# A change to a kernel

A Trainium2 kernel in raw Bass. Each change is traced through the code before it is run; then its result is given, and at the end why.

## The inputs

From the reference program:

~~~python
kernel_name = 'mk_macaron_d1_jaxref_r8_813a41'
~~~

The reference program's inputs, by name, type and shape:

~~~text
L0_attn_x: float32 [16, 512, 128]
L0_attn_Wq: float32 [128, 128]
L0_attn_bq: float32 [128]
L0_attn_Wk: float32 [128, 128]
L0_attn_bk: float32 [128]
L0_attn_Wv: float32 [128, 128]
L0_attn_bv: float32 [128]
L0_attn_Wo: float32 [128, 128]
L0_attn_bo: float32 [128]
L0_attn_head_mask: float32 [16]
L0_ffn_gate_w: float32 [8, 128]
L0_ffn_w_gate: float32 [8, 128, 176]
L0_ffn_w_up: float32 [8, 128, 176]
L0_ffn_w_down: float32 [8, 176, 128]
L0_ffn_sw_gate: float32 [128, 352]
L0_ffn_sw_up: float32 [128, 352]
L0_ffn_sw_down: float32 [352, 128]
~~~

## The kernel

This version passes the check below. Parts that the changes do not touch are left out, as marked.

~~~python
import concourse.bass as bass
from concourse import mybir
from contextlib import ExitStack
F32 = mybir.dt.float32
F32R = mybir.dt.float32r
BF16 = mybir.dt.bfloat16
ALU = mybir.AluOpType
ACT = mybir.ActivationFunctionType
AX = mybir.AxisListType
P = 128
D = 128
E, F, FS = 8, 176, 352
ROUTED, HID = E * F, E * F + FS
TILES = -(-HID // P)
RTILES = ROUTED // P
S = 512
NT = S // P
NB = 16
HEAD = 4
PARTS = 3
# ... lines 21 to 24 left out
PRODUCTS = ((0, 0), (0, 1), (1, 0))
# ... lines 26 to 30 left out
X_USES = ("m1", "o3", "norm", "out", "m2", "o0", "v", "x", "m3", "o1", "q", "k", "m0", "o2")
EPS = 1e-5
# ... lines 33 to 37 left out
class Turn:
    def __init__(self, j, k):
        self.j, self.k, self.par = j, k, k % 2
    def count(self, per, more=0):
        const = self.k * per + more
        return const if isinstance(self.j, int) else self.j * (2 * per) + const
    def half(self, per, more=0):
        const = (self.k // 2) * per + more
        return const if isinstance(self.j, int) else self.j * per + const
    def step(self, n):
        return Turn(self.j, self.k + n)
    def of(self, dram):
        return dram[self.k] if isinstance(self.j, int) else dram[self.j * 2 + self.k]
def need(eng, sem, value):
    if isinstance(value, int) and value <= 0:
        return
    eng.wait_ge(sem, value)
# ... lines 55 to 62 left out
def setup(nc, dram, w):
    with ExitStack() as ctx:
        sb = lambda name, shape: ctx.enter_context(nc.sbuf_tensor(name, shape, F32))
        sem = lambda name: ctx.enter_context(nc.semaphore(name))
        gate, up = sb("gate_full", [P, HID]), sb("up_full", [P, HID])
# ... lines 68 to 74 stand in the diff
        pool_filled = sem("pool_filled")
        block = ctx.enter_context(nc.Block())
        full_rows = HID // P * P
        last = width(TILES - 1)
        splits = [(gate_loaded, 32, gate[:], w.gate[0][:], w.gate[1][:]),
                  (up_loaded, 32, up[:], w.up[0][:], w.up[1][:]),
                  (down_loaded, 48, down[:, 0:TILES - 1, :], w.down[0][:, 0:TILES - 1, :], w.down[1][:, 0:TILES - 1, :]),
                  (down_loaded, 48, down[0:last, TILES - 1, :], w.down[0][0:last, TILES - 1, :],
                   w.down[1][0:last, TILES - 1, :]),
                  (qk_loaded, 32, wq[:], w.wq[0][:], w.wq[1][:]),
                  (qk_loaded, 32, wk[:], w.wk[0][:], w.wk[1][:])]
        @block.sync
# ... lines 87 to 94 stand in the diff
            sp.dma_start(w.gate_w[:], dram["gate_w_t"]).then_inc(attn_loaded, 16)
            sp.dma_start(w.rank[:], dram["rank"]).then_inc(attn_loaded, 16)
            sp.dma_start(w.wv[:], dram["wv_t"]).then_inc(attn_loaded, 16)
            sp.dma_start(wo[:], dram["wo_t"]).then_inc(attn_loaded, 16)
            sp.dma_start(mask_rows[:], dram["head_mask"].rearrange("(p a) -> p a", a=1)).then_inc(attn_loaded, 16)
            sp.dma_start(w.bq[:], dram["bq"].rearrange("(p a) -> p a", a=1)).then_inc(attn_loaded, 16)
            sp.dma_start(w.bk[:], dram["bk"].rearrange("(p a) -> p a", a=1)).then_inc(attn_loaded, 16)
            for dst, name in ((w.bv, "bv"), (w.bo, "bo")):
                sp.dma_start(dst[:], dram[name].rearrange("(a n) -> a n", a=1)
                             .to_broadcast([P, dram[name].shape[0]])).then_inc(attn_loaded, 16)
            sp.wait_ge(attn_loaded, 16 * 9)
# ... lines 106 to 112 stand in the diff
                          ).then_inc(down_loaded, 16)
            act.dma_start(down[0:last, TILES - 1, :], dram["sw_down"][full_rows - ROUTED:FS, :]
                          ).then_inc(down_loaded, 16)
            act.dma_start(w.ident[:], dram["identity"]).then_inc(consts_loaded, 16)
            act.dma_start(selector[:], dram["selector"]).then_inc(consts_loaded, 16)
            for loaded, value, full, high, _ in splits:
                act.wait_ge(loaded, value)
                nc.scalar.activation(high, full, ACT.Copy).then_inc(high_done, 1)
# ... lines 121 to 128 left out
        def _(dve):
            nc.vector.memset(w.minus_half[:], -0.5)
            nc.vector.memset(w.selector[:], 0.0).then_inc(selector_cleared, 1)
            for n, (_, _, full, high, low) in enumerate(splits):
                dve.wait_ge(high_done, n + 1)
                nc.vector.tensor_tensor(low, full, high.bitcast(F32), ALU.subtract).then_inc(low_done, 1)
# ... lines 135 to 142 left out
class NormBuffers:
    def __init__(self, sb):
        self.stats = sb("stats", [P, NT, 6])
        self.mean_sum, self.mean_diff, self.m2 = sb("mean_sum", [P, NT]), sb("mean_diff", [P, NT]), sb("m2", [P, NT])
        self.mean, self.diff2, self.var_within = sb("mean", [P, NT]), sb("diff2", [P, NT]), sb("var_within", [P, NT])
        self.var_eps, self.rstd = sb("var_eps", [P, NT]), sb("rstd", [P, NT])
def normalisation(nc, dve, x_in, xn, n, x_in_loaded, stats_done, var_ready, rstd_ready, normed, xn_turned):
    V = nc.vector
    STEPS = 3
    def norm_stats(b):
        dve.wait_ge(x_in_loaded[b.par], b.half(16, 16))
        for t in range(NT):
            last = V.bn_stats(n.stats[:, t, :], x_in[b.par][:, t, :])
        last.then_inc(stats_done, 1)
    def norm_var(b):
        even_mean, even_m2, odd_mean, odd_m2 = (n.stats[:, :, i] for i in (1, 2, 4, 5))
        dve.wait_ge(stats_done, b.count(STEPS, 1))
        V.tensor_tensor(n.mean_sum[:], even_mean, odd_mean, ALU.add)
        V.tensor_tensor(n.mean_diff[:], even_mean, odd_mean, ALU.subtract)
        V.tensor_tensor(n.m2[:], even_m2, odd_m2, ALU.add).then_inc(stats_done, 1)
        dve.wait_ge(stats_done, b.count(STEPS, 2))
        V.tensor_scalar(n.mean[:], n.mean_sum[:], 0.5, None, ALU.mult)
        V.scalar_tensor_tensor(n.diff2[:], n.mean_diff[:], 0.25, n.mean_diff[:], ALU.mult, ALU.mult)
        V.tensor_scalar(n.var_within[:], n.m2[:], 1.0 / D, EPS, ALU.mult, ALU.add).then_inc(stats_done, 1)
        dve.wait_ge(stats_done, b.count(STEPS, 3))
        need(dve, rstd_ready, b.count(1))
        V.tensor_tensor(n.var_eps[:], n.diff2[:], n.var_within[:], ALU.add).then_inc(var_ready, 1)
    def norm_apply(b):
        dve.wait_ge(rstd_ready, b.count(1, 1))
        need(dve, xn_turned, b.count(1))
        for t in range(NT):
            last = V.tensor_scalar(xn[:, t, :], x_in[b.par][:, t, :], n.mean[:, t:t + 1],
                                   n.rstd[:, t:t + 1], ALU.subtract, ALU.mult)
        last.then_inc(normed, 1)
    return norm_stats, norm_var, norm_apply
def statistics(nc, dve, x_in, n, x_in_loaded, stats_done, var_ready, applied, steps_applied):
    V = nc.vector
    STEPS = 3
    def norm_stats(b):
        dve.wait_ge(x_in_loaded[b.par], b.half(16, 16))
        for t in range(NT):
            last = V.bn_stats(n.stats[:, t, :], x_in[b.par][:, t, :])
        last.then_inc(stats_done, 1)
    def norm_var(b):
        even_mean, even_m2, odd_mean, odd_m2 = (n.stats[:, :, i] for i in (1, 2, 4, 5))
        dve.wait_ge(stats_done, b.count(STEPS, 1))
        V.tensor_tensor(n.mean_sum[:], even_mean, odd_mean, ALU.add)
        V.tensor_tensor(n.mean_diff[:], even_mean, odd_mean, ALU.subtract)
        V.tensor_tensor(n.m2[:], even_m2, odd_m2, ALU.add).then_inc(stats_done, 1)
        dve.wait_ge(stats_done, b.count(STEPS, 2))
        need(dve, applied, b.count(steps_applied))
        V.tensor_scalar(n.mean[:], n.mean_sum[:], 0.5, None, ALU.mult)
        V.scalar_tensor_tensor(n.diff2[:], n.mean_diff[:], 0.25, n.mean_diff[:], ALU.mult, ALU.mult)
        V.tensor_scalar(n.var_within[:], n.m2[:], 1.0 / D, EPS, ALU.mult, ALU.add).then_inc(stats_done, 1)
        dve.wait_ge(stats_done, b.count(STEPS, 3))
        V.tensor_tensor(n.var_eps[:], n.diff2[:], n.var_within[:], ALU.add).then_inc(var_ready, 1)
    return norm_stats, norm_var
# ... lines 200 to 205 stand in the diff
        sem = lambda n: ctx.enter_context(nc.semaphore(f"{name}_{n}"))
        pair = lambda make, n, *a: [make(f"{n}{i}", *a) for i in range(2)]
# ... lines 208 to 224 stand in the diff
        hid_high = [sb(f"hid_high{i}", [P, S], F32R) for i in range(RING)]
        hid_low = [sb(f"hid_low{i}", [P, S], F32R) for i in range(RING)]
        yt = sb("yt", [P, S])
        p_gate, p_up = pair(pb, "p_gate"), pair(pb, "p_up")
        p_spread = pb("p_spread")
        p_y = pair(pb, "p_y")
        p_prep = pb("p_prep")
# ... lines 232 to 237 stand in the diff
        route_step = sem("route_step")
        combine_turned, combine_copied = sem("combine_turned"), sem("combine_copied")
        gate_ready, up_ready, spread_ready = sem("gate_ready"), sem("up_ready"), sem("spread_ready")
        silu_ready, gated_ready, weighted_ready = sem("silu_ready"), sem("gated_ready"), sem("weighted_ready")
        high_ready, low_ready, down_done = sem("high_ready"), sem("low_ready"), sem("down_done")
        y_copied, y_turned, out_ready = sem("y_copied"), sem("y_turned"), sem("out_ready")
        ROUTE_PARTS = (2, 3, 3, 3, 4, 3, 4, 4)
# ... lines 245 to 250 stand in the diff
        @block.sync
        def _(sp):
            def load_in(b):
# ... lines 254 to 261 stand in the diff
                    store(b.step(-1))
            def store(b):
# ... lines 264 to 269 stand in the diff
                sp.wait_ge(stored[par], 16 * NB // 2)
        @block.tensor
        def _(pe):
            def three(out, weights, high, low, start, stop):
                nc.tensor.matmul(out, weights[0], high, start=start, stop=False)
                nc.tensor.matmul(out, weights[1], high, start=False, stop=False)
# ... lines 276 to 295 stand in the diff
            def gate_up(b, f):
                n, cols = width(f), slice(f * P, f * P + width(f))
                need(pe, silu_ready, b.count(TILES, f - 1))
                three(p_gate[f % 2][0:n, :], [g[:, cols] for g in w.gate], xt_high[b.par][:], xt_low[b.par][:],
                      True, True).then_inc(gate_ready, 1)
# ... lines 301 to 311 stand in the diff
                pe.wait_ge(low_ready, b.count(TILES, f + 1))
                if f == 0:
                    need(pe, out_ready, b.count(1, -1))
                three(p_y[b.par][:], [d[0:n, f, :] for d in w.down], hid_high[s][0:n, :], hid_low[s][0:n, :],
                      f == 0, f == TILES - 1).then_inc(down_done, 1)
            def final_transpose(b):
                pe.wait_ge(y_copied, b.count(1, 1))
                for t in range(NT):
                    last = nc.tensor.transpose(p_y[b.par][:, t * P:(t + 1) * P], yt[:, t * P:(t + 1) * P], w.ident[:])
                last.then_inc(y_turned, 1)
            def batch(b, first, last):
# ... lines 323 to 348 stand in the diff
                down(end, f)
# ... lines 350 to 372 stand in the diff
                need(act, gated_ready, b.count(TILES, f - 1))
                nc.scalar.activation(silu[f % 2][0:n, :], p_gate[f % 2][0:n, :], ACT.Silu).then_inc(silu_ready, 1)
            def high_tile(b, f):
                n, s = width(f), slot(b, f)
                if f < RTILES:
                    act.wait_ge(weighted_ready, b.count(RTILES, f + 1))
                else:
                    act.wait_ge(gated_ready, b.count(TILES, f + 1))
                need(act, down_done, b.count(TILES, f + 1 - RING))
                nc.scalar.activation(hid_high[s][0:n, :], hidden[s][0:n, :], ACT.Copy).then_inc(high_ready, 1)
            def y_copy(b):
                act.wait_ge(down_done, b.count(TILES, TILES))
                need(act, y_turned, b.count(1))
                nc.scalar.activation(yt[:], p_y[b.par][:], ACT.Copy).then_inc(y_copied, 1)
# ... lines 387 to 422 stand in the diff
                pool.wait_ge(high_ready, b.count(TILES, f + 1))
                nc.gpsimd.tensor_tensor(hid_low[s][0:n, :], hidden[s][0:n, :],
                                        hid_high[s][0:n, :].bitcast(F32), ALU.subtract).then_inc(low_ready, 1)
            def batch(b, first, last):
                for f in range(TILES):
                    if f > 0:
# ... lines 429 to 480 stand in the diff
                                                ALU.add, ALU.mult))
                    step(V.tensor_reduce(one["total"][:], small["exps"][:], AX.X, ALU.add))
                if part == 5:
                    step(V.reciprocal(one["total_inv"][:], one["total"][:]))
# ... lines 485 to 488 left out
                if part == 6:
                    step(V.tensor_reduce(one["sum2"][:], small["picked"][:], AX.X, ALU.add))
                    step(V.tensor_scalar(one["sum2_eps"][:], one["sum2"][:], TOPK_EPS, None, ALU.add))
                    step(V.reciprocal(one["sum2_inv"][:], one["sum2_eps"][:]))
# ... lines 493 to 499 stand in the diff
                    step(V.tensor_tensor(parts[2], rest[:], parts[1], ALU.subtract))
            def gated_tile(b, f):
                n, s = width(f), slot(b, f)
                dve.wait_ge(silu_ready, b.count(TILES, f + 1))
                dve.wait_ge(up_ready, b.count(TILES, f + 1))
                if f < RTILES:
                    out = gated[f % 2]
                else:
                    need(dve, low_ready, b.count(TILES, f + 1 - RING))
                    out = hidden[s]
# ... lines 510 to 516 stand in the diff
                dve.wait_ge(y_turned, b.count(1, 1))
                dve.wait_ge(x_res_loaded[b.par], b.half(16, 16))
                need(dve, stored[b.par], b.half(16))
                V.scalar_tensor_tensor(x_out[b.par][:], p_y[b.par][:].rearrange("p (t d) -> p t d", d=D), 0.5,
                                       x_res[b.par][:], ALU.mult, ALU.add).then_inc(out_ready, 1)
            def batch(b, first, last):
                for f in range(TILES):
                    if 0 < f <= RTILES:
                        weighted_tile(b, f - 1)
# ... lines 526 to 544 stand in the diff
            residual(Turn(0, NB - 1))
def attention(nc, w, src, dst):
    UNITS = NQ * NT
    AHEAD = 8
# ... lines 549 to 553 left out
    with ExitStack() as ctx:
        sb = lambda n, shape, dt=F32: ctx.enter_context(nc.sbuf_tensor(f"attn_{n}", shape, dt))
        pb = lambda n, shape=(P, S): ctx.enter_context(nc.psum_tensor(f"attn_{n}", list(shape), F32))
        sem = lambda n: ctx.enter_context(nc.semaphore(f"attn_{n}"))
        pair = lambda make, n, *a: [make(f"{n}{i}", *a) for i in range(2)]
        x_in = pair(sb, "x_in", [P, NT, D])
# ... lines 560 to 562 left out
        centred, xn = sb("centred", [P, NT, D]), sb("xn", [P, NT, D])
        xt, xt_high, xt_low = sb("xt", [P, S]), sb("xt_high", [P, S], F32R), sb("xt_low", [P, S], F32R)
        norm = NormBuffers(sb)
# ... lines 566 to 581 left out
        x_in_loaded, x_res_loaded, stored = pair(sem, "x_in_loaded"), pair(sem, "x_res_loaded"), pair(sem, "stored")
        stats_done, var_ready, norm_step = sem("stats_done"), sem("var_ready"), sem("norm_step")
        xt_high_ready, xt_low_ready = sem("xt_high_ready"), sem("xt_low_ready")
        high_ready, low_ready = ({o: sem(f"{o}_{n}_ready") for o in "qk"} for n in ("high", "low"))
        packed = pair(sem, "packed")
        max_tile, max_read, max_split = sem("max_tile"), sem("max_read"), sem("max_split")
        max_packed = pair(sem, "max_packed")
        exp_tile, exp_ready, pv_done = sem("exp_tile"), sem("exp_ready"), sem("pv_done")
        o_copied, sums_inverted = sem("o_copied"), sem("sums_inverted")
        x_bank_filled, x_bank_drained = sem("x_bank_filled"), sem("x_bank_drained")
        bias_ready = sem("bias_ready")
# ... lines 593 to 599 left out
        def uses(b, name):
            at = X_USES.index(name)
# ... lines 602 to 605 left out
        def _(sp):
            def load_in(b):
                need(sp, norm_step, b.count(NORM_STEPS, -NORM_STEPS))
                sp.dma_start(x_in[b.par][:], b.of(src_b)).then_inc(x_in_loaded[b.par], 16)
# ... lines 610 to 615 left out
            def pack_block(b, o, c):
                part = PRODUCTS[c][o == "k"]
# ... lines 618 to 649 left out
            begin, end = Turn(0, 0), Turn(0, NB - 1)
# ... lines 651 to 661 left out
        def _(pe):
# ... lines 663 to 790 left out
            begin, end = Turn(0, 0), Turn(0, NB - 1)
# ... lines 792 to 810 left out
        def _(act):
# ... lines 812 to 837 left out
            def copy_o(b, g, turned):
                act.wait_ge(pv_done, b.count(UNITS, (g + 1) * NT))
                need(act, x_bank_filled, turned)
                nc.scalar.activation(o_raw[g % 2][:], p_o[:], ACT.Copy).then_inc(o_copied, 1)
            def copy_ot(n):
                act.wait_ge(x_bank_filled, n + 1)
                nc.scalar.activation(ot[:], p_x[:], ACT.Copy).then_inc(x_bank_drained, 1)
# ... lines 845 to 883 left out
            begin, end = Turn(0, 0), Turn(0, NB - 1)
            for n in range(2):
                b, at = begin.step(n), (0, 4)[n]
# ... lines 887 to 897 left out
        def _(pool):
            G = nc.gpsimd
            def normalise_x(b, turned):
                per_row = lambda a: a[:].unsqueeze(2).to_broadcast([P, NT, D])
# ... lines 902 to 908 stand in the diff
            def x_rest(b):
                pool.wait_ge(xt_high_ready, b.count(1, 1))
                G.tensor_tensor(xt_low[:], xt[:], xt_high[:].bitcast(F32), ALU.subtract).then_inc(xt_low_ready, 1)
            def operand_low(b, o):
# ... lines 913 to 915 left out
            def split_max(b, g, turned):
# ... lines 917 to 919 left out
                G.tensor_tensor(out[:, :, 0, :], neg_max[g % 2][:], w.zeros[:], ALU.add).then_inc(max_split, 1)
# ... lines 921 to 923 left out
            def add_bias(b, drained):
                pool.wait_ge(x_res_loaded[b.par], b.half(16, 16))
                need(pool, x_bank_drained, drained)
                G.tensor_tensor(x_bias[:], x_res[b.par][:], w.bo[:].unsqueeze(1).to_broadcast([P, NT, D]),
                                ALU.add).then_inc(bias_ready, 1)
# ... lines 929 to 943 left out
            begin = Turn(0, 0)
# ... lines 945 to 953 left out
        def _(dve):
            V = nc.vector
            norm_stats, norm_var = statistics(nc, dve, x_in, norm, x_in_loaded, stats_done, var_ready,
# ... lines 957 to 966 left out
            def copy_values(b, n):
                dve.wait_ge(x_bank_filled, n + 1)
                need(dve, pv_done, b.count(UNITS, -UNITS))
                V.tensor_tensor(values[b.par][:, :, :, 0:HD],
                                p_x[:].rearrange("p (t h d) -> p t h d", t=NT, d=HD),
                                w.bv[:].rearrange("p (h d) -> p h d", d=HD).unsqueeze(1)
                                .to_broadcast([P, NT, HEADS, HD]), ALU.add).then_inc(x_bank_drained, 1)
            def normalise(b, g, n):
# ... lines 975 to 979 left out
                V.tensor_tensor(out, quads[:, :, :, 0:HD], sums_inv[:].unsqueeze(3)
                                .to_broadcast([P, NT, QUAD, HD]), ALU.mult).then_inc(x_bank_drained, 1)
            def residual(b, n):
# ... lines 983 to 985 left out
                V.tensor_tensor(x_out[b.par][:], p_x[:].rearrange("p (t d) -> p t d", d=D), x_bias[:],
                                ALU.add).then_inc(x_bank_drained, 1)
# ... lines 988 to 1015 left out
            begin, end = Turn(0, 0), Turn(0, NB - 1)
# ... lines 1017 to 1026 left out
class Weights:
    def __init__(self, nc, ctx):
        sb = lambda name, shape, dt=F32: ctx.enter_context(nc.sbuf_tensor(name, shape, dt))
        both = lambda name, shape: [sb(f"{name}_high", shape, F32R), sb(f"{name}_low", shape, F32R)]
        self.gate, self.up = both("gate", [P, HID]), both("up", [P, HID])
        self.down = both("down", [P, TILES, D])
        self.wq, self.wk = both("wq", [P, D]), both("wk", [P, D])
        self.wv, self.wo = sb("wv", [P, D]), sb("wo", [P, D])
        self.bq, self.bk, self.bv, self.bo = sb("bq", [P, 1]), sb("bk", [P, 1]), sb("bv", [P, D]), sb("bo", [P, D])
# ... lines 1036 to 1043 stand in the diff
def program(nc, dram, out):
    after_ffn = nc.dram_tensor("after_ffn", [NB * S, D], F32, kind="Internal").ap()
    after_attn = nc.dram_tensor("after_attn", [NB * S, D], F32, kind="Internal").ap()
    with ExitStack() as ctx:
        w = Weights(nc, ctx)
# ... lines 1049 to 1054 left out
def kernel(**inputs):
# ... lines 1056 to 1058 left out
    data = {k.replace("L0_attn_", "").replace("L0_ffn_", ""): np.asarray(v) for k, v in inputs.items()}
    arrays = {k: data[k] for k in ("x", "bq", "bk", "bv", "bo", "head_mask", "w_gate", "w_up", "w_down",
                                   "sw_gate", "sw_up", "sw_down")}
    by_d = lambda a: a.reshape(-1, NQ, QUAD, HD).transpose(0, 2, 3, 1).reshape(a.shape)
    arrays |= {"bq": by_d(data["bq"]), "bk": by_d(data["bk"])}
    arrays |= {"wq_t": by_d(data["Wq"].T), "wk_t": by_d(data["Wk"].T), "wv_t": data["Wv"].T, "wo_t": data["Wo"].T,
               "gate_w_t": data["gate_w"].T}
# ... lines 1066 to 1072 stand in the diff
    dram = {k[3:]: nc.dram_tensor(k, a.shape, mybir.dt.from_np(a.dtype), kind="ExternalInput").ap()
            for k, a in arrays.items()}
    out = nc.dram_tensor("out", (NB, S, D), F32, kind="ExternalOutput").ap()
    program(nc, dram, out)
    result = run_bass_kernel_spmd(nc, [arrays], core_ids=[0])
    return result.results[0]["out"]
~~~

## The check

Each version is built for the chip and then run in the instruction-level simulator with its race detector on. The run must end, and the outputs must be finite and agree with the reference within bounds. A version can fail by a data race, a semaphore race, a deadlock, NaN or inf, wrong values, a read of memory that it has not written, or a refusal by the build. The simulator fills memory that was never written with NaN and refuses most reads of bytes that still belong to an earlier tile.

## Change 1, to the kernel above

~~~diff
--- before.py
+++ after.py
@@ -68,7 +68,7 @@
         down = sb("down_full", [P, TILES, D])
         wq, wk = sb("wq_full", [P, D]), sb("wk_full", [P, D])
         wo, mask_rows = sb("wo_full", [P, D]), sb("mask_rows", [P, 1])
-        selector = sb("selector_full", [PARTS * E, ROUTED])
+        selector = sb("selector_full", [PARTS * E, P])
         gate_loaded, up_loaded, down_loaded = sem("gate_loaded"), sem("up_loaded"), sem("down_loaded")
         qk_loaded, attn_loaded, consts_loaded = sem("qk_loaded"), sem("attn_loaded"), sem("consts_loaded")
         selector_cleared, high_done, low_done = sem("selector_cleared"), sem("high_done"), sem("low_done")
@@ -87,8 +87,7 @@
         def _(sp):
             for dst, routed, shared, loaded in ((gate, dram["w_gate"], dram["sw_gate"], gate_loaded),
                                                 (up, dram["w_up"], dram["sw_up"], up_loaded)):
-                sp.dma_start(dst[:, 0:ROUTED].rearrange("d (e f) -> d e f", e=E),
-                             routed.rearrange("e d f -> d e f")).then_inc(loaded, 16)
+                sp.dma_start(dst[:, 0:ROUTED], routed).then_inc(loaded, 16)
                 sp.dma_start(dst[:, ROUTED:HID], shared).then_inc(loaded, 16)
             sp.dma_start(wq[:], dram["wq_t"]).then_inc(qk_loaded, 16)
             sp.dma_start(wk[:], dram["wk_t"]).then_inc(qk_loaded, 16)
@@ -106,7 +105,7 @@
         @block.scalar
         def _(act):
             act.dma_start(down[:, 0:RTILES, :],
-                          dram["w_down"].rearrange("e f d -> (e f) d").rearrange("(t p) d -> p t d", p=P)
+                          dram["w_down"]
                           ).then_inc(down_loaded, 16)
             act.dma_start(down[:, RTILES:TILES - 1, :],
                           dram["sw_down"][0:full_rows - ROUTED, :].rearrange("(t p) d -> p t d", p=P)
@@ -200,6 +199,7 @@
 def ffn(nc, name, w, src, dst):
     LAG = 3
     RING = 4
+    NT2 = 2 * NT
     with ExitStack() as ctx:
         sb = lambda n, shape, dt=F32: ctx.enter_context(nc.sbuf_tensor(f"{name}_{n}", shape, dt))
         pb = lambda n, shape=(P, S): ctx.enter_context(nc.psum_tensor(f"{name}_{n}", list(shape), F32))
@@ -208,17 +208,19 @@
         x_in = pair(sb, "x_in", [P, NT, D])
         x_res = pair(sb, "x_res", [P, NT, D])
         x_out = pair(sb, "x_out", [P, NT, D])
-        xn = sb("xn", [P, NT, D])
-        xt = sb("xt", [P, S])
+        xn = pair(sb, "xn", [P, NT, D])
+        xt = pair(sb, "xt", [P, S])
         xt_high, xt_low = pair(sb, "xt_high", [P, S], F32R), pair(sb, "xt_low", [P, S], F32R)
-        norm = NormBuffers(sb)
-        small = {n: sb(n, [P, NT, E]) for n in
+        stats = sb("stats", [P, NT2, 6])
+        moment = {n: sb(n, [P, NT2]) for n in
+                  ("mean_sum", "mean_diff", "m2", "mean", "diff2", "var_within", "var_eps", "rstd", "shift")}
+        small = {n: sb(n, [P, NT2, E]) for n in
                  ("z", "tanh", "first_ranks", "first", "z2", "is_second", "second_ranks", "second",
                   "chosen", "denominator", "exps", "inverse", "scores", "picked", "combine", "rest")}
-        one = {n: sb(n, [P, NT]) for n in
+        one = {n: sb(n, [P, NT2]) for n in
                ("top", "first_rank", "top2", "second_rank", "total", "total_inv", "sum2", "sum2_eps", "sum2_inv")}
-        combine_parts = sb("combine_parts", [P, NT, PARTS * E], BF16)
-        combine_t = pair(sb, "combine_t", [P, S], BF16)
+        combine_parts = sb("combine_parts", [P, NT2, PARTS * E], BF16)
+        combine_t = sb("combine_t", [P, 2, S], BF16)
         silu = pair(sb, "silu", [P, S])
         gated = pair(sb, "gated", [P, S])
         hidden = [sb(f"hidden{i}", [P, S]) for i in range(RING)]
@@ -232,6 +234,7 @@
         x_in_loaded, x_res_loaded, stored = pair(sem, "x_in_loaded"), pair(sem, "x_res_loaded"), pair(sem, "stored")
         zeroed = sem("zeroed")
         stats_done, var_ready, rstd_ready = sem("stats_done"), sem("var_ready"), sem("rstd_ready")
+        shift_ready = sem("shift_ready")
         normed, xn_turned, xt_copied = sem("normed"), sem("xn_turned"), sem("xt_copied")
         xt_high_ready, xt_low_ready = sem("xt_high_ready"), sem("xt_low_ready")
         logits_ready, z_ready, tanh_ready = sem("logits_ready"), sem("z_ready"), sem("tanh_ready")
@@ -245,6 +248,7 @@
         ROUTE_STEPS = sum(ROUTE_PARTS)
         src_b = src.rearrange("(b p t) d -> b p t d", p=P, t=NT)
         dst_b = dst.rearrange("(b p t) d -> b p t d", p=P, t=NT)
+        followed = lambda b: not (isinstance(b.j, int) and b.k >= NB - 2)
         slot = lambda turn, f: (turn.par * TILES + f) % RING
         assert 2 * TILES % RING == 0
         block = ctx.enter_context(nc.Block())
@@ -254,8 +258,9 @@
                 need(sp, normed, b.count(1, -1))
                 sp.dma_start(x_in[b.par][:], b.of(src_b)).then_inc(x_in_loaded[b.par], 16)
             def batch(b, first, last):
-                if not last:
-                    load_in(b.step(1))
+                if followed(b) and b.par == 0:
+                    load_in(b.step(2))
+                    load_in(b.step(3))
                 need(sp, out_ready, b.count(1, -1))
                 sp.dma_start(x_res[b.par][:], b.of(src_b)).then_inc(x_res_loaded[b.par], 16)
                 if not first:
@@ -264,6 +269,7 @@
                 sp.wait_ge(out_ready, b.count(1, 1))
                 sp.dma_start(b.of(dst_b), x_out[b.par][:]).then_inc(stored[b.par], 16)
             load_in(Turn(0, 0))
+            load_in(Turn(0, 1))
             all_batches(sp, batch)
             store(Turn(0, NB - 1))
             for par in range(2):
@@ -276,20 +282,24 @@
                 return nc.tensor.matmul(out, weights[0], low, start=False, stop=stop)
             def prep_transpose(b):
                 pe.wait_ge(normed, b.count(1, 1))
-                need(pe, combine_copied, b.count(1))
+                if b.par == 0:
+                    need(pe, combine_copied, b.half(1))
+                else:
+                    pe.wait_ge(xt_copied, b.count(1))
                 for t in range(NT):
-                    last = nc.tensor.transpose(p_prep[:, t * P:(t + 1) * P], xn[:, t, :], w.ident[:])
+                    last = nc.tensor.transpose(p_prep[:, t * P:(t + 1) * P], xn[b.par][:, t, :], w.ident[:])
                 last.then_inc(xn_turned, 1)
             def prep_logits(b):
-                pe.wait_ge(xt_copied, b.count(1, 1))
-                for t in range(NT):
-                    last = nc.tensor.matmul(p_prep[:, t * E:(t + 1) * E], xt[:, t * P:(t + 1) * P],
+                pe.wait_ge(xt_copied, b.count(1, 2))
+                for t in range(NT2):
+                    half, cols = t // NT, slice(t % NT * P, (t % NT + 1) * P)
+                    last = nc.tensor.matmul(p_prep[:, t * E:(t + 1) * E], xt[half][:, cols],
                                             w.gate_w[:], start=True, stop=True)
                 last.then_inc(logits_ready, 1)
             def prep_combine(b):
-                pe.wait_ge(route_step, b.count(ROUTE_STEPS, ROUTE_STEPS))
+                pe.wait_ge(route_step, b.half(ROUTE_STEPS, ROUTE_STEPS))
                 out = p_prep[:].bitcast(BF16)
-                for t in range(NT):
+                for t in range(NT2):
                     last = nc.tensor.transpose(out[0:PARTS * E, t * P:(t + 1) * P],
                                                combine_parts[:, t, :], w.ident16[:])
                 last.then_inc(combine_turned, 1)
@@ -301,11 +311,10 @@
                 need(pe, gated_ready, b.count(TILES, f - 1))
                 three(p_up[f % 2][0:n, :], [u[:, cols] for u in w.up], xt_high[b.par][:], xt_low[b.par][:],
                       True, True).then_inc(up_ready, 1)
-            def spread(b, f):
-                need(pe, weighted_ready, b.count(RTILES, f))
-                if f == 0:
-                    pe.wait_ge(combine_copied, b.count(1, 1))
-                nc.tensor.matmul(p_spread[:], w.selector[:, f * P:(f + 1) * P], combine_t[b.par][:],
+            def spread(b):
+                need(pe, weighted_ready, b.count(RTILES))
+                pe.wait_ge(combine_copied, b.half(1, 1))
+                nc.tensor.matmul(p_spread[:], w.selector[:], combine_t[:, b.par, :],
                                  start=True, stop=True).then_inc(spread_ready, 1)
             def down(b, f):
                 n, s = width(f), slot(b, f)
@@ -323,26 +332,29 @@
                 pe.wait_ge(xt_low_ready, b.count(1, 1))
                 for f in range(TILES):
                     gate_up(b, f)
-                    if f == 0 and first:
-                        prep_combine(b)
                     if f >= LAG:
                         down(b, f - LAG)
                     elif not first:
                         down(b.step(-1), TILES + f - LAG)
-                    if f < RTILES:
-                        spread(b, f)
+                    if f == 0:
+                        spread(b)
                     if f == 4 and not first:
                         final_transpose(b.step(-1))
-                    if not last:
-                        if f == 3:
-                            prep_transpose(b.step(1))
-                        if f == 4:
+                    if followed(b) and b.par == 0:
+                        if f == 8:
+                            prep_transpose(b.step(2))
+                        if f == 11:
+                            prep_transpose(b.step(3))
+                    if followed(b) and b.par == 1:
+                        if f == 0:
                             prep_logits(b.step(1))
-                        if f == TILES - 1:
+                        if f == 11:
                             prep_combine(b.step(1))
-            pe.wait_ge(zeroed, 2)
+            pe.wait_ge(zeroed, 1)
             prep_transpose(Turn(0, 0))
+            prep_transpose(Turn(0, 1))
             prep_logits(Turn(0, 0))
+            prep_combine(Turn(0, 0))
             all_batches(pe, batch)
             end = Turn(0, NB - 1)
             for f in range(TILES - LAG, TILES):
@@ -350,23 +362,31 @@
             final_transpose(end)
         @block.scalar
         def _(act):
+            def norm_apply(b):
+                act.wait_ge(shift_ready, b.half(1, 1))
+                need(act, xn_turned, b.count(1, -1))
+                for t in range(NT):
+                    at = b.par * NT + t
+                    last = nc.scalar.activation(xn[b.par][:, t, :], x_in[b.par][:, t, :], ACT.Identity,
+                                                bias=moment["shift"][:, at:at + 1], scale=moment["rstd"][:, at:at + 1])
+                last.then_inc(normed, 1)
             def xt_copy(b):
                 act.wait_ge(xn_turned, b.count(1, 1))
-                need(act, logits_ready, b.count(1))
-                need(act, xt_low_ready, b.count(1))
-                nc.scalar.activation(xt[:], p_prep[:], ACT.Copy).then_inc(xt_copied, 1)
+                need(act, logits_ready, b.half(1))
+                need(act, xt_low_ready, b.count(1, -1))
+                nc.scalar.activation(xt[b.par][:], p_prep[:], ACT.Copy).then_inc(xt_copied, 1)
             def xt_split(b):
                 act.wait_ge(xt_copied, b.count(1, 1))
                 need(act, up_ready, b.count(TILES, -TILES))
-                nc.scalar.activation(xt_high[b.par][:], xt[:], ACT.Copy).then_inc(xt_high_ready, 1)
+                nc.scalar.activation(xt_high[b.par][:], xt[b.par][:], ACT.Copy).then_inc(xt_high_ready, 1)
             def tanh(b):
-                act.wait_ge(z_ready, b.count(1, 1))
+                act.wait_ge(z_ready, b.half(1, 1))
                 nc.scalar.activation(small["tanh"][:], small["z"][:], ACT.Tanh, scale=0.5).then_inc(tanh_ready, 1)
             def combine_copy(b):
-                act.wait_ge(combine_turned, b.count(1, 1))
-                need(act, spread_ready, b.count(RTILES, -RTILES))
-                nc.scalar.activation(combine_t[b.par][0:PARTS * E, :], p_prep[:].bitcast(BF16)[0:PARTS * E, 0:S],
-                                     ACT.Copy).then_inc(combine_copied, 1)
+                act.wait_ge(combine_turned, b.half(1, 1))
+                need(act, spread_ready, b.count(1))
+                nc.scalar.activation(combine_t[0:PARTS * E, :, :].rearrange("p b s -> p (b s)"),
+                                     p_prep[:].bitcast(BF16)[0:PARTS * E, :], ACT.Copy).then_inc(combine_copied, 1)
             def silu_tile(b, f):
                 n = width(f)
                 act.wait_ge(gate_ready, b.count(TILES, f + 1))
@@ -387,36 +407,48 @@
             def batch(b, first, last):
                 for f in range(TILES):
                     silu_tile(b, f)
-                    if f == 0:
-                        combine_copy(b)
                     if f > 0:
                         high_tile(b, f - 1)
                     elif not first:
                         high_tile(b.step(-1), TILES - 1)
                     if f == 3 and not first:
                         y_copy(b.step(-1))
-                    if not last:
+                    if f == 5 and not last:
+                        xt_split(b.step(1))
+                    if followed(b) and b.par == 0:
+                        if f == 6:
+                            norm_apply(b.step(2))
+                        if f == 8:
+                            norm_apply(b.step(3))
+                        if f == 9:
+                            xt_copy(b.step(2))
+                        if f == 12:
+                            xt_copy(b.step(3))
+                    if followed(b) and b.par == 1:
                         if f == 3:
-                            xt_copy(b.step(1))
-                        if f == 4:
-                            xt_split(b.step(1))
-                        if f == 6:
                             tanh(b.step(1))
+                        if f == 12:
+                            combine_copy(b.step(1))
+            norm_apply(Turn(0, 0))
+            norm_apply(Turn(0, 1))
             xt_copy(Turn(0, 0))
+            xt_copy(Turn(0, 1))
             xt_split(Turn(0, 0))
             tanh(Turn(0, 0))
+            combine_copy(Turn(0, 0))
             all_batches(act, batch)
             high_tile(Turn(0, NB - 1), TILES - 1)
             y_copy(Turn(0, NB - 1))
         @block.gpsimd
         def _(pool):
-            def rstd_batch(b):
-                pool.wait_ge(var_ready, b.count(1, 1))
+            def rstd_duo(b):
+                pool.wait_ge(var_ready, b.half(1, 1))
                 need(pool, normed, b.count(1))
-                nc.gpsimd.tensor_tensor(norm.rstd[:], norm.var_eps[:], w.minus_half[:], ALU.pow).then_inc(rstd_ready, 1)
+                nc.gpsimd.tensor_tensor(moment["rstd"][:], moment["var_eps"][:], w.minus_half[:],
+                                        ALU.pow).then_inc(rstd_ready, 1)
             def xt_rest(b):
                 pool.wait_ge(xt_high_ready, b.count(1, 1))
-                nc.gpsimd.tensor_tensor(xt_low[b.par][:], xt[:], xt_high[b.par][:].bitcast(F32),
+                nc.gpsimd.tensor_tensor(xt_low[b.par][:], xt[b.par][:], xt_high[b.par][:].bitcast(F32),
                                         ALU.subtract).then_inc(xt_low_ready, 1)
             def low_tile(b, f):
                 n, s = width(f), slot(b, f)
@@ -429,52 +461,77 @@
                         low_tile(b, f - 1)
                     elif not first:
                         low_tile(b.step(-1), TILES - 1)
-                    if not last:
-                        if f == 1:
-                            rstd_batch(b.step(1))
-                        if f == 5:
-                            xt_rest(b.step(1))
-            for par in range(2):
-                nc.gpsimd.memset(combine_t[par][:], 0.0).then_inc(zeroed, 1)
-            rstd_batch(Turn(0, 0))
+                    if f == 4 and followed(b) and b.par == 0:
+                        rstd_duo(b.step(2))
+                    if f == 6 and not last:
+                        xt_rest(b.step(1))
+            nc.gpsimd.memset(combine_t[:], 0.0).then_inc(zeroed, 1)
+            rstd_duo(Turn(0, 0))
             xt_rest(Turn(0, 0))
             all_batches(pool, batch)
             low_tile(Turn(0, NB - 1), TILES - 1)
         @block.vector
         def _(dve):
             V = nc.vector
-            per_token = lambda a: a[:].unsqueeze(2).to_broadcast([P, NT, E])
-            logits = p_prep[:, 0:NT * E].rearrange("p (t e) -> p t e", e=E)
-            norm_stats, norm_var, norm_apply = normalisation(
-                nc, dve, x_in, xn, norm, x_in_loaded, stats_done, var_ready, rstd_ready, normed, xn_turned)
+            per_token = lambda a: a[:].unsqueeze(2).to_broadcast([P, NT2, E])
+            logits = p_prep[:, 0:NT2 * E].rearrange("p (t e) -> p t e", e=E)
+            m = moment
+            STATS_STEPS = 4
+            def norm_stats(b):
+                dve.wait_ge(x_in_loaded[b.par], b.half(16, 16))
+                for t in range(NT):
+                    last = V.bn_stats(stats[:, b.par * NT + t, :], x_in[b.par][:, t, :])
+                last.then_inc(stats_done, 1)
+            def norm_var(b, part):
+                even_mean, even_m2, odd_mean, odd_m2 = (stats[:, :, i] for i in (1, 2, 4, 5))
+                if part == 0:
+                    dve.wait_ge(stats_done, b.half(STATS_STEPS, 2))
+                    V.tensor_tensor(m["mean_sum"][:], even_mean, odd_mean, ALU.add)
+                    V.tensor_tensor(m["mean_diff"][:], even_mean, odd_mean, ALU.subtract)
+                    V.tensor_tensor(m["m2"][:], even_m2, odd_m2, ALU.add).then_inc(stats_done, 1)
+                if part == 1:
+                    dve.wait_ge(stats_done, b.half(STATS_STEPS, 3))
+                    need(dve, shift_ready, b.half(1))
+                    V.tensor_scalar(m["mean"][:], m["mean_sum"][:], 0.5, None, ALU.mult)
+                    V.scalar_tensor_tensor(m["diff2"][:], m["mean_diff"][:], 0.25, m["mean_diff"][:], ALU.mult, ALU.mult)
+                    V.tensor_scalar(m["var_within"][:], m["m2"][:], 1.0 / D, EPS, ALU.mult, ALU.add
+                                    ).then_inc(stats_done, 1)
+                    dve.wait_ge(stats_done, b.half(STATS_STEPS, 4))
+                    need(dve, rstd_ready, b.half(1))
+                    V.tensor_tensor(m["var_eps"][:], m["diff2"][:], m["var_within"][:], ALU.add).then_inc(var_ready, 1)
+                if part == 2:
+                    dve.wait_ge(rstd_ready, b.half(1, 1))
+                    need(dve, normed, b.count(1))
+                    V.scalar_tensor_tensor(m["shift"][:], m["mean"][:], -1.0, m["rstd"][:], ALU.mult, ALU.mult
+                                           ).then_inc(shift_ready, 1)
             def route(b, part):
-                z, rank = small["z"], w.rank
+                z, rank = small["z"], w.rank[:, 0:1, :].to_broadcast([P, NT2, E])
                 done = [sum(ROUTE_PARTS[:part])]
                 def step(instruction):
                     instruction.then_inc(route_step, 1)
                     done[0] += 1
-                    dve.wait_ge(route_step, b.count(ROUTE_STEPS, done[0]))
+                    dve.wait_ge(route_step, b.half(ROUTE_STEPS, done[0]))
                 if part == 0:
-                    dve.wait_ge(logits_ready, b.count(1, 1))
-                    need(dve, tanh_ready, b.count(1))
+                    dve.wait_ge(logits_ready, b.half(1, 1))
+                    need(dve, tanh_ready, b.half(1))
                     step(V.tensor_reduce(one["top"][:], logits, AX.X, ALU.max))
                     V.tensor_tensor(z[:], logits, per_token(one["top"]), ALU.subtract).then_inc(z_ready, 1)
-                    dve.wait_ge(z_ready, b.count(1, 1))
-                    step(V.scalar_tensor_tensor(small["first_ranks"][:], z[:], 0.0, rank[:], ALU.is_equal, ALU.mult))
+                    dve.wait_ge(z_ready, b.half(1, 1))
+                    step(V.scalar_tensor_tensor(small["first_ranks"][:], z[:], 0.0, rank, ALU.is_equal, ALU.mult))
                 if part == 1:
                     step(V.tensor_reduce(one["first_rank"][:], small["first_ranks"][:], AX.X, ALU.max))
-                    step(V.tensor_tensor(small["first"][:], rank[:], per_token(one["first_rank"]), ALU.is_equal))
+                    step(V.tensor_tensor(small["first"][:], rank, per_token(one["first_rank"]), ALU.is_equal))
                     step(V.scalar_tensor_tensor(small["z2"][:], small["first"][:], -3e38, z[:], ALU.mult, ALU.add))
                 if part == 2:
                     step(V.tensor_reduce(one["top2"][:], small["z2"][:], AX.X, ALU.max))
                     step(V.tensor_tensor(small["is_second"][:], small["z2"][:], per_token(one["top2"]), ALU.is_equal))
-                    step(V.tensor_tensor(small["second_ranks"][:], small["is_second"][:], rank[:], ALU.mult))
+                    step(V.tensor_tensor(small["second_ranks"][:], small["is_second"][:], rank, ALU.mult))
                 if part == 3:
                     step(V.tensor_reduce(one["second_rank"][:], small["second_ranks"][:], AX.X, ALU.max))
-                    step(V.tensor_tensor(small["second"][:], rank[:], per_token(one["second_rank"]), ALU.is_equal))
+                    step(V.tensor_tensor(small["second"][:], rank, per_token(one["second_rank"]), ALU.is_equal))
                     step(V.tensor_tensor(small["chosen"][:], small["first"][:], small["second"][:], ALU.add))
                 if part == 4:
-                    dve.wait_ge(tanh_ready, b.count(1, 1))
+                    dve.wait_ge(tanh_ready, b.half(1, 1))
                     step(V.tensor_scalar(small["denominator"][:], small["tanh"][:], -1.0, 1.0, ALU.mult, ALU.add))
                     step(V.reciprocal(small["inverse"][:], small["denominator"][:]))
                     step(V.scalar_tensor_tensor(small["exps"][:], small["tanh"][:], 1.0, small["inverse"][:],
@@ -493,7 +550,7 @@
                     step(V.scalar_tensor_tensor(cw[:], small["picked"][:], SCALE, per_token(one["sum2_inv"]),
                                                 ALU.mult, ALU.mult))
                 if part == 7:
-                    need(dve, combine_turned, b.count(1))
+                    need(dve, combine_turned, b.half(1))
                     step(V.tensor_copy(parts[0], cw[:]))
                     step(V.tensor_tensor(rest[:], cw[:], parts[0], ALU.subtract))
                     step(V.tensor_copy(parts[1], rest[:]))
@@ -510,7 +567,7 @@
                 V.tensor_tensor(out[0:n, :], silu[f % 2][0:n, :], p_up[f % 2][0:n, :], ALU.mult).then_inc(gated_ready, 1)
             def weighted_tile(b, f):
                 dve.wait_ge(gated_ready, b.count(TILES, f + 1))
-                dve.wait_ge(spread_ready, b.count(RTILES, f + 1))
+                dve.wait_ge(spread_ready, b.count(1, 1))
                 need(dve, low_ready, b.count(TILES, f + 1 - RING))
                 V.tensor_tensor(hidden[slot(b, f)][:], gated[f % 2][:], p_spread[:], ALU.mult).then_inc(weighted_ready, 1)
             def residual(b):
@@ -526,19 +583,21 @@
                     gated_tile(b, f)
                     if f == 5 and not first:
                         residual(b.step(-1))
-                    if not last:
-                        if f == 0:
-                            norm_stats(b.step(1))
-                        if f == 1:
-                            norm_var(b.step(1))
-                        if f == 2:
-                            norm_apply(b.step(1))
-                        if 5 <= f < 5 + len(ROUTE_PARTS):
-                            route(b.step(1), f - 5)
+                    if followed(b) and b.par == 0:
+                        if f < 2:
+                            norm_stats(b.step(2 + f))
+                        if f in (2, 3):
+                            norm_var(b.step(2), f - 2)
+                        if f == 5:
+                            norm_var(b.step(2), 2)
+                    if followed(b) and b.par == 1:
+                        if 2 <= f < 2 + len(ROUTE_PARTS):
+                            route(b.step(1), f - 2)
             begin = Turn(0, 0)
             norm_stats(begin)
-            norm_var(begin)
-            norm_apply(begin)
+            norm_stats(Turn(0, 1))
+            for part in range(3):
+                norm_var(begin, part)
             for part in range(len(ROUTE_PARTS)):
                 route(begin, part)
             all_batches(dve, batch)
@@ -902,7 +961,7 @@
                 at = lambda n: b.count(NORM_STEPS, n)
                 pool.wait_ge(var_ready, b.count(1, 1))
                 G.tensor_tensor(centred[:], x_in[b.par][:], per_row(norm.mean), ALU.subtract).then_inc(norm_step, 1)
-                G.tensor_tensor(norm.rstd[:], norm.var_eps[:], w.minus_half[:], ALU.pow).then_inc(norm_step, 1)
+                G.tensor_tensor(norm.rstd[:], norm.var_eps[:], w.minus_half[:, 0:NT], ALU.pow).then_inc(norm_step, 1)
                 pool.wait_ge(norm_step, at(2))
                 need(pool, x_bank_filled, turned)
                 G.tensor_tensor(xn[:], centred[:], per_row(norm.rstd), ALU.mult).then_inc(norm_step, 1)
@@ -1036,8 +1095,8 @@
         self.gate_w = sb("gate_w", [P, E])
         self.rank = sb("rank", [P, NT, E])
         self.ident, self.ident16 = sb("ident", [P, P]), sb("ident16", [P, P], BF16)
-        self.selector = sb("selector", [P, ROUTED], BF16)
-        self.minus_half = sb("minus_half", [P, NT])
+        self.selector = sb("selector", [P, P], BF16)
+        self.minus_half = sb("minus_half", [P, 2 * NT])
         self.pack = {o: [sb(f"{o}_pack{i}", [P, NQ, S], F32R) for i in range(2)] for o in "qk"}
         self.values = [sb(f"values{i}", [P, NT, HEADS, COLS]) for i in range(2)]
         self.zeros = sb("zeros", [P, QUAD, NT])
@@ -1066,7 +1125,12 @@
     arrays["head_mask"] = np.repeat(data["head_mask"], HD)
     arrays["identity"] = np.eye(P, dtype=np.float32)
     arrays["rank"] = np.ascontiguousarray(np.broadcast_to(np.arange(E, 0, -1, dtype=np.float32), (P, NT, E)))
-    expert = np.arange(ROUTED) // F
+    tile_units = P // E
+    units = lambda a: a.reshape(E, -1, RTILES, tile_units, a.shape[-1])
+    by_tile = lambda a: units(a.transpose(0, 2, 1)[:, None]).transpose(4, 2, 0, 3, 1).reshape(D, ROUTED)
+    arrays |= {"w_gate": by_tile(data["w_gate"]), "w_up": by_tile(data["w_up"]),
+               "w_down": data["w_down"].reshape(E, RTILES, tile_units, D).transpose(0, 2, 1, 3).reshape(P, RTILES, D)}
+    expert = np.arange(P) // tile_units
     arrays["selector"] = (np.arange(PARTS * E)[:, None] % E == expert[None, :]).astype(np.float32)
     arrays = {f"in_{k}": np.ascontiguousarray(a) for k, a in arrays.items()}
     nc = bacc.Bacc("TRN2", target_bir_lowering=False, num_devices=1)
~~~

### Trace

1. Hunks in order.
 - Setup: `selector_full` becomes [24, 128]; gate, up and down loads take host-permuted arrays.
 - `ffn` buffers: `xn` and `xt` are pairs; `stats`, `moment`, `small`, `one` and `combine_parts` hold NT2 = 8 token tiles; `combine_t` is [P, 2, S] BF16.
 - New `shift_ready` and `followed`.
 - SP: loads two batches at even turns.
 - PE: transpose per batch; logits and combine per duo; one `spread` per batch.
 - ACT: takes over `norm_apply`; `xt_copy`, `tanh` and `combine_copy` are moved.
 - Pool: `rstd_duo`, one `zeroed` memset.
 - DVE: duo statistics in three parts, duo routing on odd batches, `weighted_tile` wait changed.
 - Attention: `w.minus_half[:, 0:NT]`. Weights: `w.selector` [P, P], `minus_half` [P, 8]. Host: permutation and new selector.

2. Host layout. ROUTED = 1408, RTILES = 11, `tile_units` = 16, F = 176 = 11·16. `by_tile` goes [E,D,F] → [E,1,F,D] → [8,1,11,16,D], and transpose(4,2,0,3,1) gives [D,11,8,16,1]. Column f·128 + e·16 + u is expert e, unit f·16+u. `w_down` becomes [8,16,11,D], reshaped (128, 11, D): partition e·16+u, tile f. The two agree. `expert = arange(128)//16` holds for every f, so one selector and one `p_spread` serve all 11 routed tiles. Shared columns 1408..1759 are untouched.

3. PSUM size. Banks: p_gate 2, p_up 2, p_spread 1, p_y 2, p_prep 1, eight in all. `prep_combine` writes 8·128 BF16 = 2048 bytes, exactly one bank. These are transposes at even, aligned offsets and do not accumulate. Logits take 64 fp32 columns, eight single matmuls on disjoint columns, so a later `start=True` has no open group to disturb.

4. SBUF. `xn` and `xt` add 4 KiB and `small` about 2 KiB; `w.selector` gives back 2560 bytes. The growth is small.

5. Statistics semaphore. Per duo: two `norm_stats`, part 0, part 1 make four, matching `STATS_STEPS = 4`. Duo 0 waits 2, 3, 4; duo 1 (turn 2, half = 4) waits 6, 7, 8. All increments are DVE's.
 Does part 1 overwrite `mean` before the old shift was formed? `need(dve, shift_ready, b.half(1))` covers it. `var_eps` against Pool: `rstd_ready` half(1). `shift` against ACT: `normed` count, 2 for turn 2.

6. `rstd` has two readers, the DVE shift and ACT. Pool waits only on `normed`. ACT's `norm_apply` waits `shift_ready`, which increments after the DVE read, so `normed >= 2` carries both.

7. `norm_apply(b)` writes `xn[par]`, last read by the transpose of b-2. `xn_turned >= b-1` is that transpose. It computes rstd·x − mean·rstd, the same value up to rounding. A [P,1] bias and scale are legal for ACTIVATE. The read of `x_in` is ordered through DVE's load waits and `shift_ready`. The reload waits `normed, b.count(1, -1)`: turn 2 needs 1, turn 3 needs 2, turn 4 needs 3. Each names the exact last reader, and statistics precede it.

8. `p_prep` sequence, duo 0. transpose(0) waits `normed` 1; `xt_copy(0)` waits `xn_turned` 1; transpose(1) waits `xt_copied` 1; `xt_copy(1)`; logits wait `xt_copied` 2. DVE reads the logits; combine waits `route_step` 26 (2+3+3+3+4+3+4+4); ACT copies.
 Duo 1: transpose(2) waits `combine_copied` 1, transpose(3) waits `xt_copied` 3, logits wait 4, combine waits 52. No two engines hold the bank unordered.

9. `xt[par]` reuse. Readers are logits, `xt_split` and `xt_rest`. `xt_copy(2)` needs `logits_ready` 1 and `xt_low_ready` 1; `xt_copy(3)` needs `xt_low_ready` 2, from `xt_rest(1)` at Pool f=6 of batch 0. `xt_rest` follows `xt_high_ready`, so the split is covered too. `xt_split(2)` waits `up_ready` 14, releasing `xt_high[0]` and, through `xt_high_ready`, `xt_low[0]`.

10. `combine_t` and `p_spread`. `combine_copy(2)` waits `spread_ready` 2, after both matmuls read duo 0. spread(1) waits `weighted_ready` 11; spread(2) waits 22 and `combine_copied` 2. `weighted_tile` waits `spread_ready` b+1. Rows 24..127 come from the memset; PE waits `zeroed` 1 before anything, and ACT's copy follows PE's turn, so memset and copy are ordered.

11. Deadlock, prologue. DVE stats(0), stats(1), parts 0 and 1; Pool rstd; part 2; ACT apply twice; PE and ACT alternate as in step 8; DVE part 0 of routing gives z, ACT splits and then does tanh, DVE finishes, PE turns, ACT copies. SP issued both loads before its loop. No cycle.

12. Deadlock, even batch 0. DVE f=3 gives `var_ready` 2; Pool f=4 first needs low_tile(3), hence high(3) at ACT f=4 and weighted(3) at DVE f=4, both before the DVE wait at f=5. ACT f=6 needs that shift. PE f=8 needs `normed` 3 from ACT f=6; ACT f=9 copies; PE f=11 needs `normed` 4 (ACT f=8) and `xt_copied` 3 (ACT f=9); ACT f=12 copies. high(8) at ACT f=9 needs down(4), issued by PE at f=7, so the slower ring wait is also satisfied.

13. Odd batch 1. PE f=0 logits need `xt_copied` 4, already issued on ACT in batch 0. DVE f=2 makes z, ACT f=3 tanh, DVE f=6 part 4 uses it, f=9 ends routing, PE f=11 turns, ACT f=12 copies, PE batch 2 spreads. `y_copy(0)` at ACT f=3 needs PE downs at f≤2, which do not wait on tanh.

14. Routing hazards. `z` waits `tanh_ready` half(1); `combine_parts` waits `combine_turned` half(1). `rank` is a size-1 slice broadcast to 8 tiles, and all NT copies were equal. Each step waits its own `route_step` on DVE, which the Trainium skill's vector page calls for on a same-engine read after write.

15. Tail. Is a prefetch past batch 15 possible? `followed` excludes only integer turns with k ≥ 14. Batch 12 loads 14 and 15; batch 13 routes duo 14; 14 and 15 prepare nothing except `xt_split(15)` and `xt_rest(15)` under `not last`. If batch 14 ran with a symbolic j, it would load rows 16 and 17. `all_batches` stands in lines left out, so this rests on the shape implied by `NB - 2`; no printed line shows a fault.

16. Attention's `var_eps` is [P, NT], matched by the new slice. The line that copies `selector_full` into `w.selector` is left out; both tensors and the DRAM array shrink to 128 columns together.

17. Weighing. No printed line yields a fault. The riskiest new access is the shared `p_prep` bank over two transposes, logits and combine, closed by `pe.wait_ge(xt_copied, b.count(1, 2))` and `need(pe, combine_copied, b.half(1))`. Residual doubt lies in the hidden loop shape and a rounding flip in near-tied routing. The forecast is a pass.

Verdict before the run: it passes the check (chance of passing: 85 in 100).

### Result

The version passed the check. It also gave the right result on a Trainium2 chip.

## Why change 1 passed

A near version deadlocked:

~~~text
DeadlockException: Deadlock detected!
simulate(): machine quiescent with 47 timeline(s) still parked — deadlock:
  core 0 I-155: parked on SemWait { wait: SyncWait { sync_type: semaphore, id: 143, ant_name: Some("ffn1_out_ready"), wait_mode: sem_ge_imm, wait_value: Some(2), wait_reg: None }, receive_overhead_ns: 0 }
  core 0 I-2086: parked on SemWait { wait: SyncWait { sync_type: semaphore, id: 137, ant_name: Some("ffn1_weighted_ready"), wait_mode: sem_ge_imm, wait_value: Some(24), wait_reg: None }, receive_overhead_ns: 4 }
[cut]
~~~

From that version to this one:

~~~diff
--- before.py
+++ after.py
@@ -259,6 +259,7 @@
                 sp.dma_start(x_in[b.par][:], b.of(src_b)).then_inc(x_in_loaded[b.par], 16)
             def batch(b, first, last):
-                if followed(b):
+                if followed(b) and b.par == 0:
                     load_in(b.step(2))
+                    load_in(b.step(3))
                 need(sp, out_ready, b.count(1, -1))
                 sp.dma_start(x_res[b.par][:], b.of(src_b)).then_inc(x_res_loaded[b.par], 16)
~~~

The easiest place to break it is SP's issue order. DVE now does both statistics passes of a duo in an even batch, `norm_stats(b.step(2 + f))` at f = 0 and 1, before `residual(b.step(-1))` at f = 5. Both loads must therefore be issued before SP waits for that residual. `load_in(b.step(3))` under `if followed(b) and b.par == 0:` does this.

The near version issued only `load_in(b.step(2))` per batch. In batch 2, SP loads turn 4, then `store(1)` waits for `out_ready` 2. Turn 5's load would be issued only in batch 3. DVE stops at f = 1 in `norm_stats(5)`, short of `residual(1)` at f = 5, which would give `out_ready` 2. It also never reaches weighted tile 1 of batch 2, so the count 2·11 + 2 = 24 is not met. Both printed waits match; that I-155 is SP and I-2086 is ACT's `high_tile` is likely, since the message names no engine.

Here turn 5's load waits for `normed` 4, which ACT reaches in batch 0 at f = 8, so no cycle forms. The rule comes from the code: a wait on an in-order queue must not stand before the instruction its producer needs. The chip run is reported separately and also gave the right result.

The trace in hindsight. The forecast was right, but the risk shown by the near version was only half closed. Step 7 checked the `normed` waits of the reloads; steps 11 and 12 walked the prologue and batch 0. None placed SP's `store(1)` wait against `norm_stats(5)` in batch 2, where the near version stopped, and step 17 named `p_prep` as the riskiest place instead.

Step 6 is false in "Pool waits only on `normed`": `rstd_duo` also has `pool.wait_ge(var_ready, b.half(1, 1))`.

Steps 15 and 16 rested on left-out lines, `all_batches` and the selector copy. The pass settles both for this input, along with the doubt about near-tied routing.

To carry over. When one engine starts consuming two batches' loads in one batch, walk the loading queue in the first steady batch and check that both loads are issued before any store wait whose producer comes later on the consuming engine.
